# Patch embedding, state-space token mixing and two-expert routing of tokens

A Trainium2 kernel in raw Bass, and a series of changes to it. Each change is traced through the code, then its result is given.

The kernel embeds 64 images as 38 tokens each, in NT = 22 tiles of up to 114 rows, mixes the tokens with a gated scan and sends each token to two of eight experts. Each phase is a block of engine programs, mostly software pipelines built by `steps` or `each_tile`, and counted semaphores order one engine against another. During the first and third phases the expert weights pass through two halves of `cut`: a load, a scalar Copy to a high part, a vector subtraction to a low part and two stores, 44 pieces in all. The expert phase reads the split weights from three slots of `wts`, which the sync engine fills one expert at a time. `w_ready` tells the tensor engine that an expert's weights are there, and `dn_ok` tells the sync engine that a slot may be overwritten.

## The inputs

The reference program's inputs, by name, type and shape:

~~~text
x: float32 [64, 3, 96, 96]
cls_tok: float32 [1, 1, 256]
L0_tok_W: float32 [768, 256]
L0_tok_b: float32 [256]
L0_tok_cls_token: float32 [1, 1, 256]
L0_tok_pos_embedding: float32 [1, 37, 256]
L0_tok_gamma: float32 [256]
L0_tok_beta: float32 [256]
L0_attn_norm_scale: float32 [256]
L0_attn_norm_bias: float32 [256]
L0_attn_in_proj_w: float32 [256, 1184]
L0_attn_A_log: float32 [16]
L0_attn_dt_bias: float32 [16]
L0_attn_bcB_scale: float32 [64]
L0_attn_bcC_scale: float32 [64]
L0_attn_B_bias: float32 [64]
L0_attn_C_bias: float32 [64]
L0_attn_theta_w: float32 [256, 32]
L0_attn_D: float32 [16]
L0_attn_out_proj_w: float32 [512, 256]
L0_ffn_gate_w: float32 [8, 256]
L0_ffn_gate_up_proj: float32 [8, 2048, 256]
L0_ffn_down_proj: float32 [8, 256, 1024]
~~~

## The kernel

This version passes the check below. Parts that the changes do not touch are left out, as marked.

~~~python
import concourse.bass as bass
from concourse import mybir
from concourse.alu_op_type import AluOpType as ALU
from contextlib import ExitStack
import numpy as np
BATCH, CH, IMG, PATCH = 64, 3, 96, 16
E = 256
HP = IMG // PATCH
NP = HP * HP
D = CH * PATCH * PATCH
L = NP + 2
G3 = 3
R = G3 * L
NT = -(-BATCH // G3)
LAST = (BATCH - G3 * (NT - 1)) * L
TOK = BATCH * L
INNER, STATE, HEADS = 512, 64, 16
HD = INNER // HEADS
HALF = STATE // 2
SMALL = 2 * STATE + 2 * HEADS + HALF
PROJ = 2 * INNER + 2 * STATE + 2 * HEADS
DC, KC, YC = D // 128, E // 128, INNER // 128
NE, FF = 8, 1024
FC = FF // 128
HFF = FF // 2
ST = TOK * 2 // 128 + NE - 1
RECW = E + NE
CW = E
ACC = TOK + 128
WEXP = KC * 2 * FF + FC * E
SLOTS = 3
PIECES = 2 * NT
PIECE = -(-NE * WEXP // PIECES)
OFF_GU, OFF_DN = 0, KC * 2 * FF
PRODUCTS = [(0, 0), (0, 1), (1, 0)]
f32, i32, f32r = mybir.dt.float32, mybir.dt.int32, mybir.dt.float32r
ACT = mybir.ActivationFunctionType
AX = mybir.AxisListType
TWO_PI = 2.0 * np.pi
MAGIC = 1.5 * 2.0 ** 23
PI_HI = float(np.float32(6.28125))
PI_MD = float(np.float32(TWO_PI - 6.28125))
PI_LO = float(TWO_PI - 6.28125 - np.float32(TWO_PI - 6.28125))
PI_IN = 3.1415925
CONST = {}
def constants():
    k = np.arange(128)
    kk, ss = np.meshgrid(k, k, indexing="ij")
    same = (kk // L == ss // L) & (kk < R) & (ss < R)
    parts = [
        ("ident", np.eye(128)),
        ("causal", same & (kk < ss)),
        ("upto", same & (kk <= ss)),
        ("after", same & (kk > ss)),
        ("shift", same & (kk == ss + 1)),
# ... lines 56 to 75 left out
    ]
    at = 0
    for name, a in parts:
        CONST[name] = (at, at + a.shape[1])
        at += a.shape[1]
    return np.concatenate([np.asarray(a, np.float32) for _, a in parts], 1)
CONSTS = constants()
def program(nc, patches, base_a, base_b, gammas, betas, w_tok, w_in, w_theta, norm_cols, head_rows,
            bc_rows, w_out, w_gate, w_experts, consts, out):
    rec = nc.dram_tensor("records", (ACC, RECW), f32, kind="Internal").ap()
    acc = nc.dram_tensor("accumulator", (ACC, E), f32, kind="Internal").ap()
    parts = [nc.dram_tensor("weights_" + n, (128, PIECES * PIECE), f32, kind="Internal").ap() for n in ("high", "low")]
    with ExitStack() as top:
        def sb(ctx, name, shape, dt=f32):
            return ctx.enter_context(nc.sbuf_tensor(name, shape, dt))
        def sems(names):
            return {n: top.enter_context(nc.semaphore(n)) for n in names.split()}
        ps = top.enter_context(nc.psum_tensor("ps", [128, 8, 512], f32))
# ... lines 94 to 99 left out
        def c(name, rows=R):
            a, b = CONST[name]
            return cst[0:rows, a:b]
        with ExitStack() as mid:
            keep = dict(
                xz=sb(mid, "xz", [128, NT, 2 * INNER]),
                rot=sb(mid, "rot", [128, NT, 2, STATE]), loga=sb(mid, "loga", [128, NT, HEADS]),
                coef=sb(mid, "coef", [128, NT, HEADS]), diag=sb(mid, "diag", [128, NT, HEADS]))
            cut = dict(sems("whole_in0 whole_in1 high_ok low_ok high_out0 high_out1 low_out0 low_out1"),
                       whole=sb(mid, "whole_piece", [128, 2, PIECE]), high=sb(mid, "high_piece", [128, 2, PIECE], f32r))
            with ExitStack() as first:
                small = sb(first, "small", [128, NT, SMALL])
                with ExitStack() as ctx:
                    embed_and_project(nc, ctx, sb, sems, ps, cst, c, keep, small, cut, parts, w_experts, rec, acc, patches,
                                      base_a, base_b, gammas, betas, w_tok, w_in, w_theta, norm_cols, bc_rows, consts)
                with ExitStack() as ctx:
                    scan_coefficients(nc, ctx, sb, sems, ps, c, keep, small, head_rows)
            with ExitStack() as ctx:
                mix_tokens(nc, ctx, sb, sems, ps, c, keep, cut, parts, w_experts, rec, logits, acc, w_out, w_gate)
        with ExitStack() as ctx:
            wts = sb(ctx, "wts", [128, SLOTS, 2 * WEXP], f32r)
            wload = sems("wdma w_ready")
            with ExitStack() as inner:
                route(nc, inner, sb, sems, ps, c, logits, slot_row, tab, upto_e, onehot, rec, wts, wload, parts)
            experts(nc, ctx, sb, sems, ps, c, slot_row, tab, upto_e, onehot, rec, acc, wts, wload, parts, out)
def lag(eng, sem, i, n):
    if not isinstance(i, int) or i >= n:
        eng.wait_ge(sem, i - n + 1)
def settle(eng, sem):
    eng.sem_inc(sem, 1)
def row(t, i, rows=R):
    return t[0:rows, bass.ds(i, 1), :].rearrange("p o n -> p (o n)")
def live(i):
    return not isinstance(i, int) or 0 <= i < NT
def steps(eng, step, ahead, behind):
    lo = (behind + 3) // 2 * 2
    hi = (NT - ahead) // 2 * 2
    for n in range(-ahead, lo):
        step(n, n % 2)
    pairs(eng, step, lo, hi)
    for n in range(hi, NT + behind):
        step(n, n % 2)
def pairs(eng, step, first, last):
    assert (last - first) % 2 == 0 and first % 2 == 0
    with eng.Fori(first // 2, last // 2) as j:
        step(2 * j, 0)
        step(2 * j + 1, 1)
def load_piece(sp, cut, w_experts, p, b):
    if not isinstance(p, int) or p >= 2:
        sp.wait_ge(cut[f"low_out{b}"], 8 * (p - b))
    sp.dma_start(cut["whole"][:, b, :], w_experts[:, bass.ds(p * PIECE, PIECE)]).then_inc(cut[f"whole_in{b}"], 16)
def store_piece(sp, cut, parts, p, b):
    sp.wait_ge(cut["high_ok"], p + 1)
    sp.dma_start(parts[0][:, bass.ds(p * PIECE, PIECE)], cut["high"][:, b, :].bitcast(f32)).then_inc(cut[f"high_out{b}"], 16)
    sp.wait_ge(cut["low_ok"], p + 1)
    sp.dma_start(parts[1][:, bass.ds(p * PIECE, PIECE)], cut["whole"][:, b, :]).then_inc(cut[f"low_out{b}"], 16)
def high_of_piece(nc, act, cut, p, b):
    act.wait_ge(cut[f"whole_in{b}"], 8 * (p + 2 - b))
    if not isinstance(p, int) or p >= 2:
        act.wait_ge(cut[f"high_out{b}"], 8 * (p - b))
    nc.scalar.activation(cut["high"][:, b, :], cut["whole"][:, b, :], ACT.Copy).then_inc(cut["high_ok"], 1)
def low_of_piece(nc, dve, cut, p, b):
    dve.wait_ge(cut["high_ok"], p + 1)
    nc.vector.tensor_tensor(cut["whole"][:, b, :], cut["whole"][:, b, :], cut["high"][:, b, :].bitcast(f32),
                            ALU.subtract).then_inc(cut["low_ok"], 1)
def embed_and_project(nc, ctx, sb, sems, ps, cst, c, keep, small, cut, parts, w_experts, rec, acc, patches,
                      base_a, base_b, gammas, betas, w_tok, w_in, w_theta, norm_cols, bc_rows, consts):
# ... lines 167 to 189 left out
    empty = sb(ctx, "empty", [128, RECW])
    s = sems("passed_a wload tokload base_ok patch0 patch1 embedded pre_ok st1 mv1_ok var1_ok mean1_ok rs1_ok m1 n1 n2 "
             "hid_ok st2 mv2_ok var2_ok rcp_ok var3_ok rs2_ok u_ok ux_ok xt_ps xt_ok proj_ok silu_ok small_ok bcw_ok "
             "ms_ok rms_ok bn0 bn_ok hu_ok hu_out0 hu_out1 empty0 empty_out")
# ... lines 194 to 196 left out
    XP, ZP, SP_ = ps[0:R, 4, :], ps[0:R, 5, :], ps[0:R, 6, 0:SMALL]
    with nc.Block() as block:
        @block.sync
        def _(sp):
            sp.dma_start(pin[:, 0, :], patches[0]).then_inc(patch[0], 16)
            sp.dma_start(wt[:], w_tok).then_inc(s["tokload"], 16)
            sp.dma_start(pin[:, 1, :], patches[1]).then_inc(patch[1], 16)
            for dst, src in ((base[0:R, :], base_a), (pre[0:R, :], base_b), (cst[:], consts), (gam[0:R, :], gammas),
                             (bet[0:R, :], betas), (ncol[:], norm_cols), (wi[:], w_in), (wth[:], w_theta),
                             (bcr[0:R], bc_rows)):
                sp.dma_start(dst, src).then_inc(s["wload"], 16)
            def store_hu(i, b):
                sp.wait_ge(s["hu_ok"], i + 1)
                rows = LAST if isinstance(i, int) and i == NT - 1 else R
                sp.dma_start(acc[bass.ds(i * R, rows), :], hu[0:rows, b, :]).then_inc(hu_out[b], 16)
            def step(n, b):
                if live(n + 4) and not (isinstance(n, int) and n + 4 < 2):
                    sp.wait_ge(s["embedded"], n + 3)
                    sp.dma_start(pin[:, b, :], patches[bass.ds(n + 4, 1)].rearrange("o p n -> p (o n)")).then_inc(patch[b], 16)
                if live(n + 1):
                    load_piece(sp, cut, w_experts, n + 1, 1 - b)
                    store_hu(n + 1, 1 - b)
                if live(n):
                    store_piece(sp, cut, parts, n, b)
            steps(sp, step, 4, 0)
            sp.wait_ge(s["empty0"], 1)
            sp.dma_start(rec[TOK:ACC, :], empty[:]).then_inc(s["empty_out"], 16)
            sp.dma_start(acc[TOK:ACC, :], empty[:, 0:E]).then_inc(s["empty_out"], 16)
            sp.wait_ge(s["empty_out"], 32)
            for o in hu_out:
                sp.wait_ge(o, 16 * (NT // 2))
        @block.tensor
        def _(pe):
            ident = c("ident", 128)[0:R, 0:R]
            def embed(i, b):
                pe.wait_ge(patch[b], 8 * (i + 2 - b))
                lag(pe, s["pre_ok"], i, 2)
                for k in range(DC):
                    last = nc.tensor.matmul(tok[b], pin[:, b, k * R:(k + 1) * R], wt[:, k, :],
                                            start=(k == 0), stop=(k == DC - 1))
                last.then_inc(s["embedded"], 1)
            def turn(i, b):
                pe.wait_ge(s["ux_ok"], i + 1)
                lag(pe, s["xt_ok"], i, 2)
                for a in range(4):
                    last = nc.tensor.transpose(tps[b][:, a, :], ux[0:R, b, a // 2, (a % 2) * 128:(a % 2) * 128 + 128], ident)
                last.then_inc(s["xt_ps"], 1)
            def step(n, b):
                if live(n + 2):
                    embed(n + 2, b)
                if live(n + 1):
                    turn(n + 1, 1 - b)
                if live(n):
                    pe.wait_ge(s["xt_ok"], n + 1)
                    lag(pe, s["silu_ok"], n, 1)
                    lag(pe, s["small_ok"], n, 1)
                    if isinstance(n, int) and n == 0:
                        pe.wait_ge(s["wload"], 16 * 9)
                    for k in range(KC):
                        x = xt[:, b, 2 + k, :]
                        first, end = k == 0, k == KC - 1
                        nc.tensor.matmul(XP, x, wi[:, k, 0:INNER], start=first, stop=end)
                        nc.tensor.matmul(ZP, x, wi[:, k, INNER:2 * INNER], start=first, stop=end)
                        nc.tensor.matmul(SP_[:, 0:SMALL - HALF], x, wi[:, k, 2 * INNER:], start=first, stop=end)
                    for k in range(KC):
                        last = nc.tensor.matmul(SP_[:, SMALL - HALF:], xt[:, b, k, :], wth[:, k, :], start=(k == 0),
                                                stop=(k == KC - 1))
                    last.then_inc(s["proj_ok"], 1)
            pe.wait_ge(s["tokload"], 16)
            steps(pe, step, 2, 0)
        @block.vector
        def _(dve):
            v = nc.vector
            v.memset(empty[:], 0.0).then_inc(s["empty0"], 1)
            dve.wait_ge(s["wload"], 16 * 9)
            v.tensor_tensor(base[0:R, :], base[0:R, :], pre[0:R, :], ALU.add).then_inc(s["base_ok"], 1)
            dve.wait_ge(s["base_ok"], 1)
# ... lines 274 to 333 left out
            def norm_small(i, b):
                if not live(i):
                    return
                dve.wait_ge(s["rms_ok"], i + 1)
                for a in range(2):
                    last = v.scalar_tensor_tensor(out=bcw[0:R, a, :], in0=bcw[0:R, a, :], scalar=ms[0:R, a:a + 1],
                                                  in1=bcr[0:R, a, :], op0=ALU.mult, op1=ALU.mult)
                last.then_inc(s["bn0"], 1)
                dve.wait_ge(s["bn0"], i + 1)
                v.tensor_tensor(row(small, i)[:, 0:2 * STATE], bcw[0:R].rearrange("p a n -> p (a n)"),
                                bcr[0:R, 2:4, :].rearrange("p a n -> p (a n)"), ALU.add).then_inc(s["bn_ok"], 1)
            def step(n, b):
                take_small(n - 1, 1 - b)
                statistics(n + 2, b)
                norm_small(n - 1, 1 - b)
                tokenizer_norm(n + 2, b)
                if live(n):
                    low_of_piece(nc, dve, cut, n, b)
                mixer_norms(n + 2, b)
            steps(dve, step, 2, 1)
        @block.gpsimd
        def _(pool):
            g = nc.gpsimd
            half = c("neghalf")
            pool.wait_ge(s["wload"], 16 * 9)
            def step(n, b):
                if live(n - 1):
                    pool.wait_ge(s["ms_ok"], n)
                    g.tensor_tensor(ms[0:R, :], ms[0:R, :], half.to_broadcast([R, 2]), ALU.pow).then_inc(s["rms_ok"], 1)
                if live(n + 2):
                    i = n + 2
                    r1, r2 = rs1[0:R, b:b + 1], rs2[0:R, b, :]
                    pool.wait_ge(s["var1_ok"], i + 1)
                    g.tensor_tensor(r1, r1, half, ALU.pow).then_inc(s["rs1_ok"], 1)
                    pool.wait_ge(s["var3_ok"], i + 1)
                    g.tensor_tensor(r2, r2, half.to_broadcast([R, 2]), ALU.pow).then_inc(s["rs2_ok"], 1)
                    pool.wait_ge(s["ux_ok"], i + 1)
                    if not isinstance(i, int) or i >= 2:
                        pool.wait_ge(hu_out[b], 8 * (i - b))
                    g.tensor_tensor(hu[0:R, b, :], hid[0:R, b, :], ux[0:R, b, 0, :], ALU.add).then_inc(s["hu_ok"], 1)
            steps(pool, step, 2, 1)
        @block.scalar
        def _(act):
            a = nc.scalar
            def step(n, b):
                if live(n + 1):
                    i, q = n + 1, 1 - b
                    act.wait_ge(s["xt_ps"], i + 1)
                    lag(act, s["proj_ok"], i, 2)
                    a.activation(xt[:, q, 0:2, :], tps[q][:, 0:2, :], ACT.Copy)
                    for k in range(KC):
                        last = a.activation(xt[:, q, 2 + k, :], tps[q][:, 2 + k, :], ACT.Identity, scale=ncol[:, 0, k:k + 1],
                                            bias=ncol[:, 1, k:k + 1])
                    last.then_inc(s["xt_ok"], 1)
                if live(n):
                    act.wait_ge(s["proj_ok"], n + 1)
                    a.activation(row(keep["xz"], n)[:, 0:INNER], XP, ACT.Silu)
                    a.activation(row(keep["xz"], n)[:, INNER:], ZP, ACT.Silu).then_inc(s["silu_ok"], 1)
                    high_of_piece(nc, act, cut, n, b)
            act.wait_ge(s["wload"], 16 * 9)
            steps(act, step, 1, 0)
def scan_coefficients(nc, ctx, sb, sems, ps, c, keep, small, head_rows):
    NH = NT * HEADS
    NA = NT * 2 * HALF
    hr = sb(ctx, "hr", [128, 3, HEADS])
    ea = sb(ctx, "ea", [128, HEADS])
    dtv = sb(ctx, "dtv", [128, NT, HEADS])
    ab = sb(ctx, "ab", [128, NT, HEADS])
    el = sb(ctx, "el", [128, NT, HEADS])
    cn = sb(ctx, "cn", [128, NT, HEADS])
    cx = sb(ctx, "cx", [128, NT, HEADS])
# ... lines 405 to 413 left out
    gtt = sb(ctx, "gtt", [128, NT])
    s = sems("hload dchain abs_in abs_ok soft_ok sig_ok ea_ok cx_ok theta_ok phi_ok shift_ok ang_ok sin_ok pchain rotc_ok")
    phi = [ps[0:R, q, 0:NT // 2 * HALF].rearrange("p (t n) -> p t n", n=HALF) for q in range(2)]
    sh = ps[0:R, 2, 0:NH].rearrange("p (t n) -> p t n", n=HEADS)
    HT = NT // 2
    def r(t):
        return t[0:R]
    def over_tiles(ap, n):
        return ap.rearrange("p (o n) -> p o n", o=1).to_broadcast([R, NT, n])
    with nc.Block() as block:
        @block.sync
        def _(sp):
            sp.dma_start(hr[0:R], head_rows).then_inc(s["hload"], 16)
        @block.scalar
        def _(act):
            a = nc.scalar
            act.wait_ge(s["hload"], 16)
            a.activation(r(ea), hr[0:R, 0, :], ACT.Exp).then_inc(s["ea_ok"], 1)
            a.activation(r(el), small[0:R, :, 2 * STATE + HEADS:2 * STATE + 2 * HEADS], ACT.Exp, scale=-1.0).then_inc(s["sig_ok"], 1)
            act.wait_ge(s["abs_in"], 1)
            a.activation(r(ab), r(dtv), ACT.Abs).then_inc(s["abs_ok"], 1)
            act.wait_ge(s["abs_ok"], 1)
            a.activation(r(ab), r(ab), ACT.Exp, scale=-1.0).then_inc(s["abs_ok"], 1)
            act.wait_ge(s["abs_ok"], 2)
            a.activation(r(ab), r(ab), ACT.Ln, bias=1.0).then_inc(s["soft_ok"], 1)
            act.wait_ge(s["ang_ok"], 1)
            a.activation(r(ang), r(ang), ACT.Sin).then_inc(s["sin_ok"], 1)
        @block.tensor
        def _(pe):
            pe.wait_ge(s["theta_ok"], 1)
            for q in range(2):
                last = nc.tensor.matmul(phi[q], c("upto")[:, 0:R], th[0:R, q * HT:(q + 1) * HT, :], start=True, stop=True)
            last.then_inc(s["phi_ok"], 1)
            pe.wait_ge(s["cx_ok"], 1)
            nc.tensor.matmul(sh, c("shift")[:, 0:R], r(cx), start=True, stop=True).then_inc(s["shift_ok"], 1)
        @block.vector
        def _(dve):
# ... lines 451 to 479 left out
            for part in (PI_HI, PI_MD, PI_LO):
                link(v.scalar_tensor_tensor(out=ang[0:R].rearrange("p t a n -> p (t a n)"),
                                            in0=kf[0:R].rearrange("p t a n -> p (t a n)"), scalar=-part,
                                            in1=ang[0:R].rearrange("p t a n -> p (t a n)"), op0=ALU.mult, op1=ALU.add))
            v.tensor_scalar(r(ang), r(ang), PI_IN, -PI_IN, ALU.min, ALU.max).then_inc(s["ang_ok"], 1)
# ... lines 485 to 501 left out
        def _(pool):
            g = nc.gpsimd
            pool.wait_ge(s["sin_ok"], 1)
            re, im = small[0:R, :, STATE:STATE + HALF], small[0:R, :, STATE + HALF:2 * STATE]
            co, si = ang[0:R, :, 0, :], ang[0:R, :, 1, :]
            g.tensor_tensor(r(rc), re, co, ALU.mult)
            g.tensor_tensor(r(rd), im, si, ALU.mult).then_inc(s["pchain"], 1)
            pool.wait_ge(s["pchain"], 1)
            g.tensor_tensor(keep["rot"][0:R, :, 1, 0:HALF], r(rc), r(rd), ALU.subtract).then_inc(s["pchain"], 1)
            pool.wait_ge(s["pchain"], 2)
            g.tensor_tensor(r(rc), re, si, ALU.mult)
            g.tensor_tensor(r(rd), im, co, ALU.mult).then_inc(s["pchain"], 1)
            pool.wait_ge(s["pchain"], 3)
            g.tensor_tensor(keep["rot"][0:R, :, 1, HALF:STATE], r(rc), r(rd), ALU.add).then_inc(s["rotc_ok"], 1)
def mix_tokens(nc, ctx, sb, sems, ps, c, keep, cut, parts, w_experts, rec, logits, acc, w_out, w_gate):
# ... lines 517 to 534 left out
    rs = sb(ctx, "rs3", [128, 1])
    s = sems("passed_b w2load rot_ok bct_ps bct_ok g_ok gm_ok la_ok d_ok dec_ok wm_ok xc_ok xq_ok y_ok y1_ok yg_ok yt_ps yt_ok o_ok "
             "h1_ok st3_ok mv3_ok var4_ok rs3_ok xn_ok xnt_ps xnt_ok l_ok lg_ok h1_out0 h1_out1 xn_out0 xn_out1 hu_in0 hu_in1")
    YP = ps[0:R, 0, :]
    DP = ps[0:R, 1:3, 0:HEADS * L // 2]
    BP = ps[0:STATE, 3, 0:2 * R].rearrange("p (a r) -> p a r", a=2)
    GP, LP = ps[0:R, 4, 0:R], ps[0:R, 4, 128:128 + NE]
    TP = ps[:, 5, 0:YC * R].rearrange("p (a r) -> p a r", a=YC)
    OP = ps[0:R, 6, 0:E]
    XP = ps[:, 7, 0:KC * R].rearrange("p (a r) -> p a r", a=KC)
    h1_out, xn_out = [s["h1_out0"], s["h1_out1"]], [s["xn_out0"], s["xn_out1"]]
    hu_in = [s["hu_in0"], s["hu_in1"]]
    AHEAD, BEHIND = 3, 3
    with nc.Block() as block:
        @block.sync
        def _(sp):
            sp.dma_start(wo[:], w_out).then_inc(s["w2load"], 16)
            sp.dma_start(wg[:], w_gate).then_inc(s["w2load"], 16)
            def load_hu(i, b):
                lag(sp, s["h1_ok"], i, 2)
                rows = LAST if isinstance(i, int) and i == NT - 1 else R
                sp.dma_start(hu[0:rows, b, :], acc[bass.ds(i * R, rows), :]).then_inc(hu_in[b], 16)
            def store(i, b):
                rows = LAST if isinstance(i, int) and i == NT - 1 else R
                sp.wait_ge(s["h1_ok"], i + 1)
                sp.dma_start(acc[bass.ds(i * R, rows), :], h1[0:rows, b, :]).then_inc(h1_out[b], 16)
                sp.wait_ge(s["xn_ok"], i + 1)
                sp.dma_start(rec[bass.ds(i * R, rows), 0:E], xn[0:rows, b, :]).then_inc(xn_out[b], 16)
            def step(n, b):
                if live(n):
                    load_hu(n, b)
                if live(n + 1):
                    load_piece(sp, cut, w_experts, NT + n + 1, 1 - b)
                if live(n):
                    store_piece(sp, cut, parts, NT + n, b)
                if live(n - 2):
                    store(n - 2, b)
            steps(sp, step, 1, 2)
            for o in h1_out + xn_out:
                sp.wait_ge(o, 16 * (NT // 2))
            for o in ("high_out0", "high_out1", "low_out0", "low_out1"):
                sp.wait_ge(cut[o], 16 * NT)
        @block.tensor
        def _(pe):
            ident = c("ident", 128)[0:R, 0:R]
            def turn_bc(i, b):
                pe.wait_ge(s["rot_ok"], i + 1)
                lag(pe, s["bct_ok"], i, 1)
                settle(pe, s["passed_b"])
                for q in range(2):
# ... lines 585 to 637 left out
            def step(n, b):
                if live(n + 2):
                    turn_bc(n + 2, b)
                    decays(n + 2, b)
                scan_and_out_proj(n, b)
                if live(n - 3):
                    turn_x(n - 3, 1 - b)
                if live(n - 1):
                    turn_y(n - 1, 1 - b)
                if live(n + 2):
                    scores(n + 2, b)
                if live(n - 3):
                    gate(n - 3, 1 - b)
            pe.wait_ge(s["w2load"], 32)
            steps(pe, step, AHEAD, BEHIND)
        @block.scalar
        def _(act):
            a = nc.scalar
            def step(n, b):
                if live(n + 2):
                    i = n + 2
                    act.wait_ge(s["bct_ps"], i + 1)
                    lag(act, s["g_ok"], i, 2)
                    a.activation(bct[:, b, :, :], BP, ACT.Copy).then_inc(s["bct_ok"], 1)
                    act.wait_ge(s["d_ok"], i + 1)
                    lag(act, s["wm_ok"], i, 2)
                    a.activation(dec[0:R, b].rearrange("p (q h) l -> p q (h l)", q=2), DP, ACT.Exp).then_inc(s["dec_ok"], 1)
                if live(n - 3):
                    act.wait_ge(s["xnt_ps"], n - 2)
                    lag(act, s["l_ok"], n - 3, 1)
                    a.activation(xnt[:], XP, ACT.Copy).then_inc(s["xnt_ok"], 1)
                if live(n - 1):
                    act.wait_ge(s["yt_ps"], n)
                    lag(act, s["o_ok"], n - 1, 1)
                    a.activation(yt[:], TP, ACT.Copy).then_inc(s["yt_ok"], 1)
                if live(n):
                    high_of_piece(nc, act, cut, NT + n, b)
            steps(act, step, AHEAD, BEHIND)
        @block.vector
        def _(dve):
            v = nc.vector
            def weights(i, b):
                dve.wait_ge(s["g_ok"], i + 1)
                lag(dve, s["wm_ok"], i, 2)
                v.tensor_tensor(gm[0:R, b, :], GP, c("causal")[:, 0:R], ALU.mult).then_inc(s["gm_ok"], 1)
                dve.wait_ge(s["gm_ok"], i + 1)
                dve.wait_ge(s["dec_ok"], i + 1)
                lag(dve, s["y_ok"], i, 2)
                v.tensor_tensor(wm[0:R, b, :].rearrange("p (h g l) -> p h g l", h=HEADS, g=G3),
# ... lines 687 to 696 left out
            def low_part(i, b):
                low_of_piece(nc, dve, cut, NT + i, b)
            def residual(i, b):
                dve.wait_ge(s["o_ok"], i + 1)
                dve.wait_ge(hu_in[b], 8 * (i + 2 - b))
                lag(dve, s["xn_ok"], i, 1)
                if not isinstance(i, int) or i >= 2:
                    dve.wait_ge(h1_out[b], 8 * (i - b))
                v.tensor_tensor(h1[0:R, b, :], OP, hu[0:R, b, :], ALU.add).then_inc(s["h1_ok"], 1)
# ... lines 706 to 715 left out
            def expert_norm(i, b):
                dve.wait_ge(s["rs3_ok"], i + 1)
                lag(dve, s["xnt_ps"], i, 2)
                if not isinstance(i, int) or i >= 2:
                    dve.wait_ge(xn_out[b], 8 * (i - b))
                v.tensor_scalar(xn[0:R, b, :], h1[0:R, b, :], mv[0:R, 0:1], rs[0:R, :], ALU.subtract, ALU.mult).then_inc(s["xn_ok"], 1)
            def step(n, b):
                for stage, i, q in ((weights, n + 1, 1 - b), (low_part, n, b), (residual, n - 2, b), (gated, n, b),
                                    (take_logits, n - 3, 1 - b), (expert_norm, n - 2, b)):
                    if live(i):
                        stage(i, q)
            steps(dve, step, AHEAD, BEHIND)
        @block.gpsimd
        def _(pool):
            g = nc.gpsimd
            def heads(ap):
                return ap.rearrange("p (h d) -> p h d", h=HEADS)
            def step(n, b):
                if live(n + 3):
                    i, q = n + 3, 1 - b
                    lag(pool, s["bct_ps"], i, 2)
                    g.tensor_copy(rotb[0:R, q].rearrange("p a n -> p (a n)"),
                                  row(keep["rot"][:].rearrange("p t a n -> p t (a n)"), i)).then_inc(s["rot_ok"], 1)
                    lag(pool, s["d_ok"], i, 1)
                    g.tensor_tensor(la[0:R], row(keep["loga"], i)[:, :, None].to_broadcast([R, HEADS, L]),
                                    c("step")[:, None, :].to_broadcast([R, HEADS, L]), ALU.mult).then_inc(s["la_ok"], 1)
                if live(n + 1):
                    i, q = n + 1, 1 - b
                    lag(pool, s["y_ok"], i, 2)
                    g.tensor_tensor(heads(xc[0:R, q, :]), heads(row(keep["xz"], i)[:, 0:INNER]),
                                    row(keep["coef"], i)[:, :, None].to_broadcast([R, HEADS, HD]), ALU.mult).then_inc(s["xc_ok"], 1)
                    lag(pool, s["y1_ok"], i, 2)
                    g.tensor_tensor(heads(xq[0:R, q, :]), heads(row(keep["xz"], i)[:, 0:INNER]),
                                    row(keep["diag"], i)[:, :, None].to_broadcast([R, HEADS, HD]), ALU.mult).then_inc(s["xq_ok"], 1)
                if live(n - 2):
                    pool.wait_ge(s["var4_ok"], n - 1)
                    g.tensor_tensor(rs[0:R, :], rs[0:R, :], c("neghalf"), ALU.pow).then_inc(s["rs3_ok"], 1)
            steps(pool, step, AHEAD, BEHIND)
def load_expert(sp, wts, wload, parts, e):
    for k in range(2):
        sp.dma_start(wts[:, e % SLOTS, k * WEXP:(k + 1) * WEXP].bitcast(f32),
                     parts[k][:, e * WEXP:(e + 1) * WEXP]).then_inc(wload["wdma"], 16)
def route(nc, ctx, sb, sems, ps, c, logits, slot_row, tab, upto_e, onehot, rec, wts, wload, parts):
    mx = sb(ctx, "mx", [128, NT])
    pr = sb(ctx, "pr", [128, NT, NE])
    gt = sb(ctx, "gt", [128, NT, NE, NE])
    eq = sb(ctx, "eq", [128, NT, NE, NE])
    rank = sb(ctx, "rank", [128, NT, NE])
    comb = sb(ctx, "comb", [128, NT, NE])
    sel = sb(ctx, "sel", [128, NT, NE])
    tot = sb(ctx, "tot", [128, NE, NT])
    run_ = sb(ctx, "run_", [128, NE, NT])
    cmp_ = sb(ctx, "cmp_", [128, NE, TOK // 128])
    te = sb(ctx, "te", [128, NE])
# ... lines 770 to 774 left out
    hi = sb(ctx, "hi", [128, NT, 2])
    spare = wts[:, SLOTS - 1, :].bitcast(f32)
    A, B = NT * 2 * 128, NT * 2 * (128 + ST)
    in_tile = spare[:, 0:A].rearrange("p (t k n) -> p t k n", t=NT, k=2)
# ... lines 779 to 782 left out
    ef = sb(ctx, "ef", [128, 2, ST])
    s = sems("ls_ok ex_ok comb_ok sel_ok cnt_ok rchain lo_ok place_ok slot_ok comb_out")
    WP = ps[0:R, 0, 0:NT * NE].rearrange("p (t e) -> p t e", e=NE)
    TPS = ps[:, 1, 0:NT * NE].rearrange("p (t e) -> p e t", e=NE)
    SLOT = ps[:, 2, 0:ST]
    PARTS = 2
    TH = NT // PARTS
    def r(t):
        return t[0:R]
    with nc.Block() as block:
        @block.sync
        def _(sp):
            for e in range(SLOTS - 1):
                load_expert(sp, wts, wload, parts, e)
                if e == 0:
                    sp.wait_ge(s["comb_ok"], 1)
                    sp.dma_start(rec[0:(NT - 1) * R, CW:RECW].rearrange("(t p) w -> p t w", p=R),
                                 comb[0:R, 0:NT - 1, :]).then_inc(s["comb_out"], 16)
                    sp.dma_start(rec[(NT - 1) * R:TOK, CW:RECW], comb[0:LAST, NT - 1, :]).then_inc(s["comb_out"], 16)
                sp.wait_ge(wload["wdma"], 32 * (e + 1))
                sp.sem_inc(wload["w_ready"], 1)
            sp.wait_ge(s["comb_out"], 32)
        @block.scalar
        def _(act):
            act.wait_ge(s["ls_ok"], 1)
            nc.scalar.activation(r(pr), r(pr), ACT.Exp).then_inc(s["ex_ok"], 1)
        @block.tensor
        def _(pe):
            pe.wait_ge(s["sel_ok"], 1)
            flat = sel[0:R].rearrange("p t e -> p (t e)")
            nc.tensor.matmul(ps[0:R, 0, 0:NT * NE], c("before")[:, 0:R], flat, start=True, stop=True)
            nc.tensor.matmul(ps[:, 1, 0:NT * NE], c("ones"), flat, start=True, stop=True).then_inc(s["cnt_ok"], 1)
            for h in range(PARTS):
                pe.wait_ge(s["place_ok"], h + 1)
                for t in range(h * TH, (h + 1) * TH):
                    for k in range(2):
                        last = nc.tensor.matmul(SLOT, in_tile[0:R, t, k, :], of_tile[0:R, t, k, :],
                                                start=(t == 0 and k == 0), stop=(t == NT - 1 and k == 1))
            last.then_inc(s["slot_ok"], 1)
        @block.vector
        def _(dve):
# ... lines 824 to 884 left out
            link(v.tensor_copy(ef[:, 1, :], ef[:, 0, :]))
            for first in range(SLOTS, NE, SLOTS):
                link(v.tensor_scalar(fold[:], ef[:, 0, :], float(first), -float(SLOTS), ALU.is_ge, ALU.mult))
                link(v.tensor_tensor(ef[:, 1, :], ef[:, 1, :], fold[:], ALU.add))
            v.tensor_copy(tab[:], ef[:])
# ... lines 890 to 895 left out
def experts(nc, ctx, sb, sems, ps, c, slot_row, tab, upto_e, onehot, rec, acc, wts, wload, parts, out):
# ... lines 897 to 905 left out
    give = sb(ctx, "give", [128, 2], i32)
    s = sems("passed_c take_ok rec0 rec1 xt4_ps xhigh_ok xt4_ok gu_ok sg_ok hh_ok ht_ps hhigh_ok ht_ok dn_ok wj_ok ws_ok ys_ok add0 add1 copied")
    recd, added = [s["rec0"], s["rec1"]], [s["add0"], s["add1"]]
    GUP = [[ps[:, 2 * q, :], ps[:, 2 * q + 1, :]] for q in range(2)]
    HT = [ps[:, 4 + q, :].rearrange("p (a r) -> p a r", a=4) for q in range(2)]
    YP = ps[:, 6, 0:E]
    XP = ps[:, 7, 0:KC * 128].rearrange("p (a r) -> p a r", a=KC)
# ... lines 913 to 918 left out
        step(ST - 1, 0, True, False)
    def add_done(eng, t, b):
        if not isinstance(t, int) or t >= 2:
            eng.wait_ge(added[b], 8 * (t - b))
    with nc.Block() as block:
        @block.sync
        def _(sp):
            for e in range(SLOTS - 1, NE):
                if e >= SLOTS:
                    tiles = sp.value_load(upto_e[0:1, e - SLOTS:e - SLOTS + 1], min_val=0, max_val=ST)
                    sp.wait_ge(s["dn_ok"], 2 * tiles + 1)
                load_expert(sp, wts, wload, parts, e)
                sp.wait_ge(wload["wdma"], 32 * (e + 1))
                sp.sem_inc(wload["w_ready"], 1)
            for q in range(2):
                sp.wait_ge(added[q], 16 * ((ST + 1 - q) // 2))
            sp.dma_start(out.rearrange("b l e -> (b l) e"), acc[0:TOK, :]).then_inc(s["copied"], 16)
            sp.wait_ge(s["copied"], 16)
        @block.gpsimd
        def _(pool):
            def record(t, b):
                pool.wait_ge(s["take_ok"], t + 1)
                settle(pool, s["passed_c"])
                nc.gpsimd.indirect_dma_start(
                    out=xr[:, b, :], out_offset=None, in_=rec,
                    in_offset=bass.IndirectOffsetOnAxis(ap=take[:, b:b + 1], axis=0)).then_inc(recd[b], 16)
            def step(i, b, before, more):
                if not isinstance(i, int) or i < ST - 2:
                    pool.wait_ge(s["ws_ok"], i + 1)
                    pool.wait_ge(s["xt4_ps"], i + 1)
                    record(i + 2, b)
                if before:
                    scatter(i - 1, 1 - b)
            def scatter(t, b):
                pool.wait_ge(s["ys_ok"], t + 1)
                if not isinstance(t, int) or t >= 1:
                    pool.wait_ge(added[1 - b], 8 * t if b == 0 else 8 * (t + 1))
                settle(pool, s["passed_c"])
                nc.gpsimd.indirect_dma_start(
                    out=acc, out_offset=bass.IndirectOffsetOnAxis(ap=give[:, b:b + 1], axis=0),
                    in_=ys[:, b, :], in_offset=None, compute_op=ALU.add).then_inc(added[b], 16)
            record(0, 0)
            record(1, 1)
            each_tile(pool, step)
            scatter(ST - 1, 0)
        @block.tensor
        def _(pe):
# ... lines 966 to 972 left out
            def gate_up(i, b, q, place):
                if q == 0:
                    pe.wait_ge(s["xt4_ok"], i + 1)
                if not isinstance(i, int) or i >= 1:
                    pe.wait_ge(s["hh_ok"], 2 * i + q - 1)
                for k in range(KC):
                    for x, w in PRODUCTS:
                        for u in range(2):
                            at = w * WEXP + OFF_GU + k * 2 * FF + u * FF + q * HFF
                            last = nc.tensor.matmul(GUP[q][u], xt[:, b, x, k, :], row(wts, place, 128)[:, at:at + HFF],
                                                    start=(k == 0 and (x, w) == PRODUCTS[0]),
                                                    stop=(k == KC - 1 and (x, w) == PRODUCTS[-1]))
                last.then_inc(s["gu_ok"], 1)
            def turn(i, q):
                pe.wait_ge(s["hh_ok"], 2 * i + q + 1)
                if not isinstance(i, int) or i >= 1:
                    pe.wait_ge(s["ht_ok"], 2 * i + q - 1)
                for a in range(4):
                    last = nc.tensor.transpose(HT[q][:, a, :], hh[:, q, a * 128:(a + 1) * 128], ident)
                last.then_inc(s["ht_ps"], 1)
            def down(i, q, place):
# ... lines 994 to 996 left out
                for a in range(4):
                    for x, w in PRODUCTS:
                        at = w * WEXP + OFF_DN + (4 * q + a) * E
                        last = nc.tensor.matmul(YP, ht[:, q, x, a, :], row(wts, place, 128)[:, at:at + E],
                                                start=(q == 0 and a == 0 and (x, w) == PRODUCTS[0]),
                                                stop=(q == 1 and a == 3 and (x, w) == PRODUCTS[-1]))
                last.then_inc(s["dn_ok"], 1)
            def place_of(t):
                return pe.value_load(tab[0:1, 1, bass.ds(t, 1)], min_val=0, max_val=SLOTS - 1)
            def step(i, b, before, more):
                place = place_of(i)
                expert = pe.value_load(tab[0:1, 0, bass.ds(i, 1)], min_val=0, max_val=NE - 1)
                pe.wait_ge(wload["w_ready"], expert + 1)
                gate_up(i, b, 0, place)
                if before:
                    last_place = place_of(i - 1)
                    turn(i - 1, 1)
                    down(i - 1, 0, last_place)
                gate_up(i, b, 1, place)
                if more:
                    features(i + 1, 1 - b)
                turn(i, 0)
                if before:
                    down(i - 1, 1, last_place)
# ... lines 1021 to 1028 left out
        def _(act):
            a = nc.scalar
            def gate(i, q):
                act.wait_ge(s["gu_ok"], 2 * i + q + 1)
                if not isinstance(i, int) or i >= 1:
                    act.wait_ge(s["hh_ok"], 2 * i + q - 1)
                a.activation(sg[:, q, :], GUP[q][0], ACT.Silu).then_inc(s["sg_ok"], 1)
            def turned(i, q):
                act.wait_ge(s["ht_ps"], 2 * i + q + 1)
                if not isinstance(i, int) or i >= 1:
                    act.wait_ge(s["dn_ok"], 2 * i + q)
                a.activation(ht[:, q, 0], HT[q], ACT.Copy).then_inc(s["hhigh_ok"], 1)
            def features(t, b):
                act.wait_ge(s["xt4_ps"], t + 1)
                if not isinstance(t, int) or t >= 2:
                    act.wait_ge(s["gu_ok"], 2 * t - 2)
                a.activation(xt[:, b, 0], XP, ACT.Copy).then_inc(s["xhigh_ok"], 1)
            def step(i, b, before, more):
                gate(i, 0)
                if before:
                    turned(i - 1, 1)
                gate(i, 1)
                if more:
                    features(i + 1, 1 - b)
                turned(i, 0)
            features(0, 0)
            each_tile(act, step)
            turned(ST - 1, 1)
# ... lines 1057 to 1085 left out
            def step(i, b, before, more):
                gated(i, 0)
                if before:
                    turned(i - 1, 1)
                weights(i, b)
                if not isinstance(i, int) or i < ST - 2:
                    taking(i + 2, b)
                gated(i, 1)
                if more:
                    features(i + 1, 1 - b)
                turned(i, 0)
                if before:
                    result(i - 1, 1 - b)
# ... lines 1099 to 1104 left out
def kernel(x, cls_tok, L0_tok_W, L0_tok_b, L0_tok_cls_token, L0_tok_pos_embedding, L0_tok_gamma, L0_tok_beta,
# ... lines 1106 to 1110 left out
    def f(a):
        return np.asarray(a)
# ... lines 1113 to 1117 left out
    base_a = np.tile(np.concatenate([np.zeros_like(pos[:1]), pos], 0), (G3, 1))
    base_b = np.tile(np.concatenate([f(cls_tok)[0], f(L0_tok_cls_token)[0], np.broadcast_to(f(L0_tok_b), (NP, E))], 0), (G3, 1))
    gam = np.tile(np.concatenate([np.ones_like(pos[:1]), np.broadcast_to(f(L0_tok_gamma), (L - 1, E))], 0), (G3, 1))
    bet = np.tile(np.concatenate([np.zeros_like(pos[:1]), np.broadcast_to(f(L0_tok_beta), (L - 1, E))], 0), (G3, 1))
    def chunks(w):
        return w.reshape(-1, 128, w.shape[-1]).transpose(1, 0, 2)
# ... lines 1124 to 1139 left out
    for name, a in arrays.items():
        fed["in_" + name] = np.ascontiguousarray(a)
        args[name] = nc.dram_tensor("in_" + name, a.shape, mybir.dt.from_np(a.dtype), kind="ExternalInput").ap()
    out = nc.dram_tensor("result", (BATCH, L, E), f32, kind="ExternalOutput").ap()
# ... lines 1144 to 1146 left out
~~~

## The check

Each version is built for the chip and then run in the instruction-level simulator with its race detector on. The run must end, and the outputs must be finite and agree with the reference within bounds. A version can fail by a data race (a PSUM bank conflict among them), a semaphore race, a deadlock, NaN or inf, wrong values, a read of memory that it has not written, or a refusal by the build. The simulator fills memory that was never written with NaN and refuses most reads of bytes that still belong to an earlier tile.

## Change 1, to the kernel above

~~~diff
--- before.py
+++ after.py
@@ -28,6 +28,7 @@
 CW = E
 ACC = TOK + 128
 WEXP = KC * 2 * FF + FC * E
+TURNS = 12
 SLOTS = 3
 PIECES = 2 * NT
 PIECE = -(-NE * WEXP // PIECES)
@@ -118,7 +119,7 @@
                 mix_tokens(nc, ctx, sb, sems, ps, c, keep, cut, parts, w_experts, rec, logits, acc, w_out, w_gate)
         with ExitStack() as ctx:
             wts = sb(ctx, "wts", [128, SLOTS, 2 * WEXP], f32r)
-            wload = sems("wdma w_ready")
+            wload = sems("wdma0 wdma1 w_ready")
             with ExitStack() as inner:
                 route(nc, inner, sb, sems, ps, c, logits, slot_row, tab, upto_e, onehot, rec, wts, wload, parts)
             experts(nc, ctx, sb, sems, ps, c, slot_row, tab, upto_e, onehot, rec, acc, wts, wload, parts, out)
@@ -210,11 +211,12 @@
                 rows = LAST if isinstance(i, int) and i == NT - 1 else R
                 sp.dma_start(acc[bass.ds(i * R, rows), :], hu[0:rows, b, :]).then_inc(hu_out[b], 16)
             def step(n, b):
+                if live(n + 1):
+                    load_piece(sp, cut, w_experts, n + 1, 1 - b)
                 if live(n + 4) and not (isinstance(n, int) and n + 4 < 2):
                     sp.wait_ge(s["embedded"], n + 3)
                     sp.dma_start(pin[:, b, :], patches[bass.ds(n + 4, 1)].rearrange("o p n -> p (o n)")).then_inc(patch[b], 16)
                 if live(n + 1):
-                    load_piece(sp, cut, w_experts, n + 1, 1 - b)
                     store_hu(n + 1, 1 - b)
                 if live(n):
                     store_piece(sp, cut, parts, n, b)
@@ -345,10 +347,10 @@
             def step(n, b):
                 take_small(n - 1, 1 - b)
                 statistics(n + 2, b)
+                if live(n):
+                    low_of_piece(nc, dve, cut, n, b)
                 norm_small(n - 1, 1 - b)
                 tokenizer_norm(n + 2, b)
-                if live(n):
-                    low_of_piece(nc, dve, cut, n, b)
                 mixer_norms(n + 2, b)
             steps(dve, step, 2, 1)
         @block.gpsimd
@@ -389,7 +391,8 @@
                     act.wait_ge(s["proj_ok"], n + 1)
                     a.activation(row(keep["xz"], n)[:, 0:INNER], XP, ACT.Silu)
                     a.activation(row(keep["xz"], n)[:, INNER:], ZP, ACT.Silu).then_inc(s["silu_ok"], 1)
-                    high_of_piece(nc, act, cut, n, b)
+                if live(n + 1):
+                    high_of_piece(nc, act, cut, n + 1, 1 - b)
             act.wait_ge(s["wload"], 16 * 9)
             steps(act, step, 1, 0)
 def scan_coefficients(nc, ctx, sb, sems, ps, c, keep, small, head_rows):
@@ -561,15 +564,15 @@
                 sp.wait_ge(s["xn_ok"], i + 1)
                 sp.dma_start(rec[bass.ds(i * R, rows), 0:E], xn[0:rows, b, :]).then_inc(xn_out[b], 16)
             def step(n, b):
-                if live(n):
-                    load_hu(n, b)
                 if live(n + 1):
                     load_piece(sp, cut, w_experts, NT + n + 1, 1 - b)
+                if live(n - 1):
+                    load_hu(n - 1, 1 - b)
+                if live(n - 3):
+                    store(n - 3, 1 - b)
                 if live(n):
                     store_piece(sp, cut, parts, NT + n, b)
-                if live(n - 2):
-                    store(n - 2, b)
-            steps(sp, step, 1, 2)
+            steps(sp, step, 1, 3)
             for o in h1_out + xn_out:
                 sp.wait_ge(o, 16 * (NT // 2))
             for o in ("high_out0", "high_out1", "low_out0", "low_out1"):
@@ -670,8 +673,8 @@
                     act.wait_ge(s["yt_ps"], n)
                     lag(act, s["o_ok"], n - 1, 1)
                     a.activation(yt[:], TP, ACT.Copy).then_inc(s["yt_ok"], 1)
-                if live(n):
-                    high_of_piece(nc, act, cut, NT + n, b)
+                if live(n + 1):
+                    high_of_piece(nc, act, cut, NT + n + 1, 1 - b)
             steps(act, step, AHEAD, BEHIND)
         @block.vector
         def _(dve):
@@ -752,9 +755,16 @@
                     g.tensor_tensor(rs[0:R, :], rs[0:R, :], c("neghalf"), ALU.pow).then_inc(s["rs3_ok"], 1)
             steps(pool, step, AHEAD, BEHIND)
 def load_expert(sp, wts, wload, parts, e):
+    for turn in range(TURNS):
+        part, at = divmod(turn * 2 * WEXP // TURNS, WEXP)
+        upto = at + 2 * WEXP // TURNS
+        if turn > 1:
+            sp.wait_ge(wload[f"wdma{turn % 2}"], 8 * (e * TURNS + turn - turn % 2))
+        sp.dma_start(wts[:, e % SLOTS, part * WEXP + at:part * WEXP + upto].bitcast(f32),
+                     parts[part][:, e * WEXP + at:e * WEXP + upto]).then_inc(wload[f"wdma{turn % 2}"], 16)
     for k in range(2):
-        sp.dma_start(wts[:, e % SLOTS, k * WEXP:(k + 1) * WEXP].bitcast(f32),
-                     parts[k][:, e * WEXP:(e + 1) * WEXP]).then_inc(wload["wdma"], 16)
+        sp.wait_ge(wload[f"wdma{k}"], 8 * TURNS * (e + 1))
+    sp.sem_inc(wload["w_ready"], 1)
 def route(nc, ctx, sb, sems, ps, c, logits, slot_row, tab, upto_e, onehot, rec, wts, wload, parts):
     mx = sb(ctx, "mx", [128, NT])
     pr = sb(ctx, "pr", [128, NT, NE])
@@ -799,8 +809,6 @@
                     sp.dma_start(rec[0:(NT - 1) * R, CW:RECW].rearrange("(t p) w -> p t w", p=R),
                                  comb[0:R, 0:NT - 1, :]).then_inc(s["comb_out"], 16)
                     sp.dma_start(rec[(NT - 1) * R:TOK, CW:RECW], comb[0:LAST, NT - 1, :]).then_inc(s["comb_out"], 16)
-                sp.wait_ge(wload["wdma"], 32 * (e + 1))
-                sp.sem_inc(wload["w_ready"], 1)
             sp.wait_ge(s["comb_out"], 32)
         @block.scalar
         def _(act):
@@ -928,8 +936,6 @@
                     tiles = sp.value_load(upto_e[0:1, e - SLOTS:e - SLOTS + 1], min_val=0, max_val=ST)
                     sp.wait_ge(s["dn_ok"], 2 * tiles + 1)
                 load_expert(sp, wts, wload, parts, e)
-                sp.wait_ge(wload["wdma"], 32 * (e + 1))
-                sp.sem_inc(wload["w_ready"], 1)
             for q in range(2):
                 sp.wait_ge(added[q], 16 * ((ST + 1 - q) // 2))
             sp.dma_start(out.rearrange("b l e -> (b l) e"), acc[0:TOK, :]).then_inc(s["copied"], 16)
~~~

The change moves piece loads, subtractions and `high_of_piece` earlier, shifts `load_hu` and `store` one step later, and splits each expert load into `TURNS` copies alternating between `wdma0` and `wdma1`. Two things are to be checked: whether the reordered waits of all engines in `embed_and_project` and `mix_tokens` form no cycle, and whether every `wdma0`/`wdma1` wait in `load_expert` counts only completed copies.

In `embed_and_project`, vector step n waits in `low_of_piece` for `high_ok` n + 1, raised in scalar step n − 1. That scalar step waits for `xt_ps` n + 1 and `proj_ok` n from tensor step n − 1, which reaches back to `ux_ok` of tile n (vector step n − 2) and `small_ok` n − 1 (`take_small` in vector step n − 1). Piece n is loaded first in sync step n − 1, behind the stores of piece n − 2.

In `mix_tokens`, `residual` of tile n − 2 needs `load_hu` of that tile and `store` of tile n − 4. Both stand in sync step n − 1 ahead of `store_piece` and wait for counts n − 3, from vector step n − 2. Scalar step n − 1 there needs tiles n − 4, n − 2 and, through `wm_ok` n, n − 1, also from vector step n − 2. Every chain descends, so no cycle closes.

At turn 2 of expert e, `wdma0` has been given 6e + 1 copies, 96e + 16 in all, exactly `8 * (e * TURNS + turn - turn % 2)`. Each later turn likewise asks for its parity's full sum. The closing waits ask 96(e + 1), six copies per parity per expert, before `w_ready` rises.

Verdict: it passes the check.

Result: the version passed the check.

## Change 2, on top of change 1

~~~diff
--- before.py
+++ after.py
@@ -211,8 +211,6 @@
                 rows = LAST if isinstance(i, int) and i == NT - 1 else R
                 sp.dma_start(acc[bass.ds(i * R, rows), :], hu[0:rows, b, :]).then_inc(hu_out[b], 16)
             def step(n, b):
-                if live(n + 1):
-                    load_piece(sp, cut, w_experts, n + 1, 1 - b)
                 if live(n + 4) and not (isinstance(n, int) and n + 4 < 2):
                     sp.wait_ge(s["embedded"], n + 3)
                     sp.dma_start(pin[:, b, :], patches[bass.ds(n + 4, 1)].rearrange("o p n -> p (o n)")).then_inc(patch[b], 16)
~~~

The change deletes the `load_piece(sp, cut, w_experts, n + 1, 1 - b)` call and its `live(n + 1)` guard from the sync step of `embed_and_project`. Two things are to be checked: whether `whole_in0` and `whole_in1` reach every count that `high_of_piece` waits for, and whether each half of `cut["whole"]` holds its own piece of `w_experts` before it is read.

`high_of_piece(nc, act, cut, n + 1, 1 - b)` first runs in scalar step −1, for piece 0, and waits for `whole_in0` at 8 * (0 + 2 − 0) = 16, one landed copy. `load_piece` raises that semaphore, and its remaining call stands in the sync step of `mix_tokens`. On the way there the same sync queue meets `store_piece(sp, cut, parts, n, b)` in step 0 of `embed_and_project`, which waits for `high_ok` 1. The Copy inside `high_of_piece` is what raises `high_ok`.

The circle is closed: scalar waits for a load, sync cannot issue one before passing the store of piece 0, and that store waits for scalar. Vector step 0 stands in `low_of_piece` at the same `high_ok` 1, so the tiles behind it stop too.

Neither half of `cut["whole"]` receives any of pieces 0 to 21, so the Copy would read memory never written. That second fault is not met, because the `whole_in0` wait stands ahead of the Copy. The first load of `mix_tokens`, piece 22, would itself need `low_out0` at 176, eleven stores.

Verdict: it deadlocks.

Result: the version deadlocked.

~~~text
DeadlockException: Deadlock detected!
simulate(): machine quiescent with 16 timeline(s) still parked — deadlock:
  core 0 I-231: parked on SemWait { wait: SyncWait { sync_type: semaphore, id: 132, ant_name: Some("ux_ok"), wait_mode: sem_ge_imm, wait_value: Some(3), wait_reg: None }, receive_overhead_ns: 12 }
  core 0 I-429: parked on SemWait { wait: SyncWait { sync_type: semaphore, id: 102, ant_name: Some("high_ok"), wait_mode: sem_ge_imm, wait_value: Some(1), wait_reg: None }, receive_overhead_ns: 7 }
  core 0 I-431: parked on DeviceAcquire { device: Engine { engine: DVE, component: WAIT_STAGE }, role: OTHER, parts: DeviceParts { mask: 65535, mode: 0 } }
  core 0 I-433: parked on DeviceAcquire { device: Engine { engine: DVE, component: WAIT_STAGE }, role: OTHER, parts: DeviceParts { mask: 65535, mode: 0 } }
[cut]
~~~

## Change 3, on top of change 1

~~~diff
--- before.py
+++ after.py
@@ -673,8 +673,8 @@
                     act.wait_ge(s["yt_ps"], n)
                     lag(act, s["o_ok"], n - 1, 1)
                     a.activation(yt[:], TP, ACT.Copy).then_inc(s["yt_ok"], 1)
-                if live(n + 1):
-                    high_of_piece(nc, act, cut, NT + n + 1, 1 - b)
+                if live(n):
+                    high_of_piece(nc, act, cut, NT + n, b)
             steps(act, step, AHEAD, BEHIND)
         @block.vector
         def _(dve):
~~~

In the scalar step of `mix_tokens`, the change calls `high_of_piece` for piece `NT + n` in half `b`, instead of piece `NT + n + 1` in half `1 - b`. Two things are to be checked: whether the scalar waits ahead of `high_of_piece` never depend on the vector engine's `low_part` of the same step, and whether every piece from `NT` on raises `high_ok` once, in order.

Ahead of `high_of_piece`, scalar step n waits for `wm_ok` n + 1, the product of `weights` for tile n, which the vector engine makes in step n − 1. It waits for `xnt_ps` n − 2, tile n − 3, whose `expert_norm` ran in vector step n − 1, and for `yt_ps` n, tile n − 1, whose `gated` ran in vector step n − 1. Piece NT + n was loaded first in sync step n − 1, behind the `low_out` count of piece NT + n − 2, which comes from `low_part` of vector step n − 2. `low_part(n)` of vector step n can therefore wait for scalar step n without being waited for in return.

`embed_and_project` copies pieces 0 to 21 and leaves `high_ok` at 22. Here `live(n)` admits n = 0 to 21 once each, so pieces 22 to 43 raise it to 44. `low_part` and `store_piece` ask for NT + n + 1, 23 to 44. NT is even, so half `b` is the piece's parity. Piece 22 asks `whole_in0` for 192, twelve loads, and `high_out0` for 176, eleven stores, which are the full sums.

Verdict: it passes the check.

Result: the version passed the check.

## Change 4, on top of change 1

~~~diff
--- before.py
+++ after.py
@@ -119,7 +119,7 @@
                 mix_tokens(nc, ctx, sb, sems, ps, c, keep, cut, parts, w_experts, rec, logits, acc, w_out, w_gate)
         with ExitStack() as ctx:
             wts = sb(ctx, "wts", [128, SLOTS, 2 * WEXP], f32r)
-            wload = sems("wdma0 wdma1 w_ready")
+            wload = sems("wdma w_ready")
             with ExitStack() as inner:
                 route(nc, inner, sb, sems, ps, c, logits, slot_row, tab, upto_e, onehot, rec, wts, wload, parts)
             experts(nc, ctx, sb, sems, ps, c, slot_row, tab, upto_e, onehot, rec, acc, wts, wload, parts, out)
@@ -758,13 +758,10 @@
     for turn in range(TURNS):
         part, at = divmod(turn * 2 * WEXP // TURNS, WEXP)
         upto = at + 2 * WEXP // TURNS
-        if turn > 1:
-            sp.wait_ge(wload[f"wdma{turn % 2}"], 8 * (e * TURNS + turn - turn % 2))
+        if e > 0 or turn > 1:
+            sp.wait_ge(wload["wdma"], 16 * (e * TURNS + turn - 1))
         sp.dma_start(wts[:, e % SLOTS, part * WEXP + at:part * WEXP + upto].bitcast(f32),
-                     parts[part][:, e * WEXP + at:e * WEXP + upto]).then_inc(wload[f"wdma{turn % 2}"], 16)
-    for k in range(2):
-        sp.wait_ge(wload[f"wdma{k}"], 8 * TURNS * (e + 1))
-    sp.sem_inc(wload["w_ready"], 1)
+                     parts[part][:, e * WEXP + at:e * WEXP + upto]).then_inc(wload["wdma"], 16)
 def route(nc, ctx, sb, sems, ps, c, logits, slot_row, tab, upto_e, onehot, rec, wts, wload, parts):
     mx = sb(ctx, "mx", [128, NT])
     pr = sb(ctx, "pr", [128, NT, NE])
@@ -809,6 +806,8 @@
                     sp.dma_start(rec[0:(NT - 1) * R, CW:RECW].rearrange("(t p) w -> p t w", p=R),
                                  comb[0:R, 0:NT - 1, :]).then_inc(s["comb_out"], 16)
                     sp.dma_start(rec[(NT - 1) * R:TOK, CW:RECW], comb[0:LAST, NT - 1, :]).then_inc(s["comb_out"], 16)
+                sp.wait_ge(wload["wdma"], 16 * TURNS * (e + 1))
+                sp.sem_inc(wload["w_ready"], 1)
             sp.wait_ge(s["comb_out"], 32)
         @block.scalar
         def _(act):
@@ -936,6 +935,8 @@
                     tiles = sp.value_load(upto_e[0:1, e - SLOTS:e - SLOTS + 1], min_val=0, max_val=ST)
                     sp.wait_ge(s["dn_ok"], 2 * tiles + 1)
                 load_expert(sp, wts, wload, parts, e)
+                sp.wait_ge(wload["wdma"], 16 * TURNS * (e + 1))
+                sp.sem_inc(wload["w_ready"], 1)
             for q in range(2):
                 sp.wait_ge(added[q], 16 * ((ST + 1 - q) // 2))
             sp.dma_start(out.rearrange("b l e -> (b l) e"), acc[0:TOK, :]).then_inc(s["copied"], 16)
~~~

The change replaces `wdma0` and `wdma1` with a single `wdma` for all copies of `load_expert`, and moves the full-count wait and the `w_ready` increment to its callers. Two things are to be checked: whether each `wdma` wait between turns has a count that only completed earlier copies can supply, and whether `w_ready` rises only after all `TURNS` copies of that expert have landed.

In `load_expert` with e = 0, turns 0 and 1 skip the wait, because the guard is `if e > 0 or turn > 1:`. Both copies are therefore issued, each adding 16 to the one `wdma`. Turn 2 then waits for `16 * (e * TURNS + turn - 1)` = 16 while 32 is on its way. The first copy can meet that count, and so can the second. The DMA page of the Trainium skill says that a copy's engines finish independently and that copies in flight on one semaphore can fill each other's counts. The wait thus does not name the copy of turn 0, and the semaphore race is met at this first wait of the sync program in the `route` block. Every later turn of expert 0 can again have two copies out and asks for one copy less than the sum.

After `load_expert`, both callers wait for `16 * TURNS * (e + 1)` = 192(e + 1), the sum of all twelve copies of each expert so far, and only then raise `w_ready`. That place holds. On a chip the early pass would harm no data, since the turns write disjoint columns and nothing reads them before the full sum; the broken rule is the check's own.

Verdict: it fails with a semaphore race.

Result: the version failed with a semaphore race.

~~~text
SemaphoreRace: SP (I-2847) waits for semaphore $198 wdma >= 16, which can be met by SP (I-2844) (incremented it to 16) and also by SP (I-2845) (incremented it to 32): on hardware the wait may pass after either.
~~~

## Change 5, to the kernel above

~~~diff
--- before.py
+++ after.py
@@ -28,6 +28,7 @@
 CW = E
 ACC = TOK + 128
 WEXP = KC * 2 * FF + FC * E
+TURNS = 12
 SLOTS = 3
 PIECES = 2 * NT
 PIECE = -(-NE * WEXP // PIECES)
@@ -210,11 +211,12 @@
                 rows = LAST if isinstance(i, int) and i == NT - 1 else R
                 sp.dma_start(acc[bass.ds(i * R, rows), :], hu[0:rows, b, :]).then_inc(hu_out[b], 16)
             def step(n, b):
+                if live(n + 1):
+                    load_piece(sp, cut, w_experts, n + 1, 1 - b)
                 if live(n + 4) and not (isinstance(n, int) and n + 4 < 2):
                     sp.wait_ge(s["embedded"], n + 3)
                     sp.dma_start(pin[:, b, :], patches[bass.ds(n + 4, 1)].rearrange("o p n -> p (o n)")).then_inc(patch[b], 16)
                 if live(n + 1):
-                    load_piece(sp, cut, w_experts, n + 1, 1 - b)
                     store_hu(n + 1, 1 - b)
                 if live(n):
                     store_piece(sp, cut, parts, n, b)
@@ -345,10 +347,10 @@
             def step(n, b):
                 take_small(n - 1, 1 - b)
                 statistics(n + 2, b)
+                if live(n):
+                    low_of_piece(nc, dve, cut, n, b)
                 norm_small(n - 1, 1 - b)
                 tokenizer_norm(n + 2, b)
-                if live(n):
-                    low_of_piece(nc, dve, cut, n, b)
                 mixer_norms(n + 2, b)
             steps(dve, step, 2, 1)
         @block.gpsimd
@@ -389,7 +391,8 @@
                     act.wait_ge(s["proj_ok"], n + 1)
                     a.activation(row(keep["xz"], n)[:, 0:INNER], XP, ACT.Silu)
                     a.activation(row(keep["xz"], n)[:, INNER:], ZP, ACT.Silu).then_inc(s["silu_ok"], 1)
-                    high_of_piece(nc, act, cut, n, b)
+                if live(n + 1):
+                    high_of_piece(nc, act, cut, n + 1, 1 - b)
             act.wait_ge(s["wload"], 16 * 9)
             steps(act, step, 1, 0)
 def scan_coefficients(nc, ctx, sb, sems, ps, c, keep, small, head_rows):
@@ -670,8 +673,8 @@
                     act.wait_ge(s["yt_ps"], n)
                     lag(act, s["o_ok"], n - 1, 1)
                     a.activation(yt[:], TP, ACT.Copy).then_inc(s["yt_ok"], 1)
-                if live(n):
-                    high_of_piece(nc, act, cut, NT + n, b)
+                if live(n + 1):
+                    high_of_piece(nc, act, cut, NT + n + 1, 1 - b)
             steps(act, step, AHEAD, BEHIND)
         @block.vector
         def _(dve):
@@ -752,9 +755,13 @@
                     g.tensor_tensor(rs[0:R, :], rs[0:R, :], c("neghalf"), ALU.pow).then_inc(s["rs3_ok"], 1)
             steps(pool, step, AHEAD, BEHIND)
 def load_expert(sp, wts, wload, parts, e):
-    for k in range(2):
-        sp.dma_start(wts[:, e % SLOTS, k * WEXP:(k + 1) * WEXP].bitcast(f32),
-                     parts[k][:, e * WEXP:(e + 1) * WEXP]).then_inc(wload["wdma"], 16)
+    for turn in range(TURNS):
+        part, at = divmod(turn * 2 * WEXP // TURNS, WEXP)
+        upto = at + 2 * WEXP // TURNS
+        if e > 0 or turn > 1:
+            sp.wait_ge(wload["wdma"], 16 * (e * TURNS + turn - 1))
+        sp.dma_start(wts[:, e % SLOTS, part * WEXP + at:part * WEXP + upto].bitcast(f32),
+                     parts[part][:, e * WEXP + at:e * WEXP + upto]).then_inc(wload["wdma"], 16)
 def route(nc, ctx, sb, sems, ps, c, logits, slot_row, tab, upto_e, onehot, rec, wts, wload, parts):
     mx = sb(ctx, "mx", [128, NT])
     pr = sb(ctx, "pr", [128, NT, NE])
@@ -799,7 +806,7 @@
                     sp.dma_start(rec[0:(NT - 1) * R, CW:RECW].rearrange("(t p) w -> p t w", p=R),
                                  comb[0:R, 0:NT - 1, :]).then_inc(s["comb_out"], 16)
                     sp.dma_start(rec[(NT - 1) * R:TOK, CW:RECW], comb[0:LAST, NT - 1, :]).then_inc(s["comb_out"], 16)
-                sp.wait_ge(wload["wdma"], 32 * (e + 1))
+                sp.wait_ge(wload["wdma"], 16 * TURNS * (e + 1))
                 sp.sem_inc(wload["w_ready"], 1)
             sp.wait_ge(s["comb_out"], 32)
         @block.scalar
@@ -928,7 +935,7 @@
                     tiles = sp.value_load(upto_e[0:1, e - SLOTS:e - SLOTS + 1], min_val=0, max_val=ST)
                     sp.wait_ge(s["dn_ok"], 2 * tiles + 1)
                 load_expert(sp, wts, wload, parts, e)
-                sp.wait_ge(wload["wdma"], 32 * (e + 1))
+                sp.wait_ge(wload["wdma"], 16 * TURNS * (e + 1))
                 sp.sem_inc(wload["w_ready"], 1)
             for q in range(2):
                 sp.wait_ge(added[q], 16 * ((ST + 1 - q) // 2))
~~~

The change moves piece loads in `embed_and_project`, subtractions there and `high_of_piece` earlier, and splits each expert load into `TURNS` copies counted on one `wdma`. Two things are to be checked: whether `high_of_piece` running one piece ahead closes no wait cycle with the unchanged sync step of `mix_tokens`, and whether each `wdma` wait inside `load_expert` is satisfied only by the copies it counts.

Vector step n of `mix_tokens` waits in `low_part(n)` for the Copy of piece NT + n, issued in scalar step n − 1. That Copy needs the piece's load in sync step n − 1, behind `load_hu` of tile n − 1, whose `lag` asks for `h1_ok` n − 2: the `residual` of tile n − 3 in vector step n − 1. The load's `low_out` count comes from the stores of piece NT + n − 2 in sync step n − 2, fed by vector step n − 2. Each link leads to an earlier vector step, so this place closes no cycle.

For e = 0 the guard `if e > 0 or turn > 1:` lets turns 0 and 1 issue two copies on `wdma` with no wait between them. Turn 2 waits for 16 * (0 + 2 − 1) = 16 out of the 32 to come. Either copy can supply that 16, since nothing orders their completion, so the wait is a semaphore race on `wdma`. A chip would lose no data by it: the turns fill disjoint columns, and the caller's `16 * TURNS * (e + 1)` is the full sum before `w_ready` rises.

Verdict: it fails with a semaphore race.

Result: the version failed with a semaphore race.

~~~text
SemaphoreRace: SP (I-2823) waits for semaphore $198 wdma >= 16, which can be met by SP (I-2820) (incremented it to 16) and also by SP (I-2821) (incremented it to 32): on hardware the wait may pass after either.
~~~
